# A change to a kernel

A Trainium2 kernel in Tile for eight cores. Each change is traced through the code before it is run; then its result is given, and at the end why.

## The inputs

From the reference program:

~~~python
kernel_name = 'mk_adaln_ffn_d1_seqx_r2_a36507'
~~~

The reference program's inputs, by name, type and shape, before any split over the cores:

~~~text
x: bfloat16 [4, 1024, 1024]
fside_BxSxS_0: bfloat16 [4, 1024, 1024]
cond_512: bfloat16 [4, 256]
L0_cond_w: bfloat16 [1024]
L0_cond_u: bfloat16 [1024]
L0_ffn_weight: bfloat16 [1024, 1024]
L0_ffn_bias: bfloat16 [1024]
~~~

## The kernel

This version passes the check below.

~~~python
from contextlib import ExitStack
from concourse import mybir, bass
from concourse.libnrt import PhysicalAddress, logical_to_physical_core_id, get_dma_mask_from_physical
from concourse.masks import make_identity
AF = mybir.ActivationFunctionType
OP = mybir.AluOpType
AX = mybir.AxisListType
ET = mybir.EngineType
BF = mybir.dt.bfloat16
F32 = mybir.dt.float32
CORES = ("core_a", "core_b", "hbm")
NB = 4
ORDER = """
c1 kca0 kcb0 eka0 cpe cw c2 ce cs ekb0 c3 cu wred wsg c7 wd
id0a0 ekva0 sd0a0 id0b0 ekvb0 sl2 wpe0 sd0b0 id10 wcp0 c4 sl0 wpe1 euk0 sd10 kc1
in00 kc2 wcp1 eukve0 c5 in10 c6 sn00 ent ek1 sn10 cde0 euk1 eukvo0 wbc ek2
ekm1 ekv2 euk2 cdo0 eukve1 ekv1 id01 lne0 eukvo2 id11 sd01 xb00 lno0 rqe0 cne0 xb10
sd11 rqo0 cno0 eukvo1 nme0 aek2 in01 nmo0 eukve2 in11 a2a0 sn01 tabS cde1 id02 sig0
cdo1 id12 g00 in02 sn11 sig1 g10 f0a0 sig2 sd02 f1a0 sig3 sd12 f0b0 tabE o00
f1b0 lne1 snd00 sn02 lno1 cne1 rqe1 nme1 cno1 xb02 rqo1 in12 nmo1 xb12 sl3 cde2
a2a1 sn12 cdo2 lne2 xb13 o10 lno2 g01 cne2 snd10 xb01 rqo2 cno2 kc3 rqe2 g11
nmo2 f0a1 ek3 nme2 xb03 a2a2 f0b1 ekv3 aek3 o01 xb11 f1a1 id03 euk3 id13 snd01
g12 f1b1 g02 in03 sd03 in13 o11 eukvo3 f0a2 snd11 sd13 f0b2 eukve3 sn03 cde3 o02
cdo3 lne3 snd02 f1xa2 sn13 rqe3 cne3 lno3 rqo3 cno3 nme3 f1xb2 nmo3 f1ya2 a2a3 o1x2
f1yb2 snd1x2 o1y2 snd1y2 g03 g13 wm f0xa3 f0xb3 f0ya3 o0x3 f0yb3 snd0x3 f1xa3 o0y3 f1xb3
snd0y3 f1ya3 o1x3 f1yb3 snd1x3 o1y3 snd1y3
""".split()
ENGINE = """
wred:S wsg:V sl2:S wcp0:V c4:G sl0:S wcp1:S eukve0:V eukvo0:G ekv2:V eukve1:G ekv1:V
eukvo2:V xb00:G xb10:G eukvo1:G eukve2:G id02:V id12:V g00:V g10:G xb02:G xb12:G sl3:S
xb13:G g01:V xb01:V g11:G xb03:G ekv3:V xb11:G id03:V id13:V g12:V g02:G eukvo3:G
eukve3:G g03:V g13:V
"""
EUK = 'dass'
INJ_DVE = '23'
K4 = True
XPE = ''
LATE = '123'
WARM = 8
PD = ''
Q2 = '1'
E30 = 10686474581524.463
def input_shard_spec():
    return {
        "x": (None, CORES, None),
        "fside_BxSxS_0": (None, None, CORES),
        "L0_cond_w": (CORES,),
        "L0_cond_u": (CORES,),
        "L0_ffn_weight": (CORES, None),
    }
def kernel(tc, ins, outs):
    nc = tc.nc
    V, S, G, T, SP = nc.vector, nc.scalar, nc.gpsimd, nc.tensor, nc.sync
    x, kv, cond = ins["x"], ins["fside_BxSxS_0"], ins["cond_512"]
    w, u = ins["L0_cond_w"], ins["L0_cond_u"]
    wt, bias = ins["L0_ffn_weight"], ins["L0_ffn_bias"]
    out = outs[0]
    groups = [list(range(8))]
    with (
        tc.sbuf_pool(name="const", bufs=1) as cp,
        tc.sbuf_pool(name="work", bufs=2) as wp,
        tc.psum_pool(name="ptr", bufs=2) as ptr,
        tc.psum_pool(name="pu", bufs=2) as pu,
        tc.psum_pool(name="pf", bufs=2) as pf,
        tc.psum_pool(name="po", bufs=2) as po,
    ):
        wall = cp.tile([128, 8, 1024], BF, name="wall")
        arecv = [cp.tile([128, 8, 128], BF, name=f"arecv{b}") for b in range(NB)]
        quarters = {"2": Q2, "3": "01"}
        names = [
            [f"{h}{q}" for h in "01" for q in ("xy" if h in quarters.get(str(b), "") else " ")] for b in range(NB)
        ]
        names = [[nm.strip() for nm in ns] for ns in names]
        pieces = [
            [(512 * int(nm[0]) + 256 * (nm[1:] == "y"), 256 if nm[1:] else 512) for nm in ns] for ns in names
        ]
        orecv = [
            [cp.tile([128, 7, n], BF, name=f"orecv{b}_{lo}") for lo, n in pieces[b]] for b in range(NB)
        ]
        vts = [cp.tile([128, 2, n], BF, name=f"vt{i}") for i, n in enumerate((512, 512, 1024))]
        vt = [vts[0][:, :, :], vts[1][:, :, :], vts[2][:, :, 0:512], vts[2][:, :, 512:1024]]
        xt = [cp.tile([128, 8, 128], BF, name=f"xt{b}") for b in range(NB)]
        xrow = [cp.tile([128, 1024], BF, name=f"xrow{b}") for b in range(NB)]
        wsb = wp.tile([128, 1024], BF, name="wsb", tag="at")
        condr = cp.tile([NB, 256], BF, name="condr")
        wu = cp.tile([128, 2], BF, name="wu")
        biasb = cp.tile([128, 1024], BF, name="biasb")
        def load_xrow(b):
            SP.dma_start(out=xrow[b][:], in_=x[b])
        with tc.manual_schedule(engines={ET.SP, ET.Activation}):
            SP.dma_start(out=condr[:], in_=cond[:, :])
            for i, (lo, n) in enumerate(((0, 1), (1, 1), (2, 2))):
                SP.dma_start_transpose(out=vts[i][:], in_=kv[lo : lo + n].rearrange("b (m e) c -> (b m) (e c)", e=2))
            for b in range(NB):
                if str(b) not in XPE:
                    SP.dma_start_transpose(out=xt[b][:], in_=x[b])
            S.preload_act_table_set("natural_log_exp_and_others")
            S.dma_start(out=wu[:, 0:1], in_=w[:].rearrange("(c o) -> c o", o=1))
            S.dma_start(out=wu[:, 1:2], in_=u[:].rearrange("(c o) -> c o", o=1))
            S.dma_start(out=wsb[:], in_=wt[:, :])
            for b in map(int, XPE):
                load_xrow(b)
            SP.dma_start(out=biasb[:], in_=bias[:].rearrange("(o f) -> o f", o=1).broadcast_to([128, 1024]))
            for b in range(NB):
                if str(b) not in XPE + LATE:
                    load_xrow(b)
        pid = SP.partition_id()
        ident = cp.tile([128, 128], BF, name="ident")
        make_identity(nc, ident[:])
        def small(name, n=NB, p=128):
            return cp.tile([p, n], F32, name=name)
        ones, sums, sdiag = small("ones", 128, NB), small("sums", 1, NB), small("sdiag", NB, NB)
        tf, dec, dec2, fac, lnfac, cap, lnf, lna = (small(n) for n in ("tf", "dec", "dec2", "fac", "lnfac", "cap", "lnf", "lna"))
        half1, slackb, uf, eu, kcap, ew, e1, tiny, thirty, lnhalf, asum, al2 = (
            small(n, 1) for n in ("half1", "slackb", "uf", "eu", "kcap", "ew", "e1", "tiny", "thirty", "lnhalf", "asum", "al2")
        )
        diag = [cp.tile([128, 128], BF, name=f"diag{b}") for b in range(NB)]
        power = [ident, diag[0]] + [cp.tile([128, 128], BF, name=f"power{i}") for i in (2, 3) if K4]
        dec4 = small("dec4")
        sgn = wp.tile([128, 1024], BF, name="sgn", tag="euk")
        wdiag = cp.tile([128, 128], BF, name="wdiag")
        wmine = cp.tile([128, 1024], BF, name="wmine")
        dummy = cp.tile([128, 256], BF, name="dummy")
        xb = [[cp.tile([128, 512], F32, name=f"xb{b}{h}") for h in range(2)] for b in range(NB)]
        aek = {}
        for b in map(int, INJ_DVE):
            aek[b] = [cp.tile([128, 513], BF, name=f"aek{b}{e}") for e in range(2)]
            G.memset(aek[b][0][:, 512:513], 0.0)
            G.memset(aek[b][1][:, 0:1], 0.0)
        engine = {n: {"S": S, "V": V, "G": G}[e] for n, e in (p.split(":") for p in ENGINE.split())}
        st = [dict(v=vt[b]) for b in range(NB)]
        g = {}
        ops = {}
        with (
            tc.manual_schedule(engines={ET.Activation, ET.PE, ET.DVE, ET.Pool, ET.SP}),
            ExitStack() as stack,
        ):
            def ent():
                cc = g["cc"] = stack.enter_context(
                    tc.collective(
                        replica_groups=groups,
                        shared_outs=[wall[:]] + [t[:] for t in arecv] + [t[:] for ts in orecv for t in ts],
                        sems=1 + NB + sum(len(p) for p in pieces) + 3,
                    )
                )
                g["sw"], g["sa"], g["so"], g["loc"] = cc.sems[0], cc.sems[1 : 1 + NB], cc.sems[1 + NB : -3], cc.sems[-3:]
            sent = []
            def warm(n, pool=po, **kw):
                ps = pool.tile([128, 512], F32, **kw) if kw else pool.tile([128, 512], F32, name="pout")
                for _ in range(n):
                    T.matmul(ps[:, 0:256], dummy[:, 0:128], dummy[:], start=True, stop=True)
            def c1():
                V.tensor_reduce(sums[:], condr[:], AX.X, OP.add)
                V.tensor_scalar(sdiag[:], ident[0:NB, 0:NB], sums[:, 0:1], None, OP.mult)
            def cpe():
                g["pc"] = pu.tile([128, NB], F32, name="pc", tag="u")
                T.matmul(g["pc"][:], ones[:], sdiag[:], start=True, stop=True)
            def cw():
                S.activation(ew[:], wu[:, 0:1], AF.Exp)
                S.activation(e1[:], ew[:], AF.Exp, scale=-1.0, bias=lnhalf[:, 0:1])
            def c2():
                V.tensor_scalar(tf[:], g["pc"][:], -1.0, 80.0, OP.mult, OP.min)
            def ce():
                S.activation(tf[:], tf[:], AF.Exp)
            def c3():
                V.tensor_scalar(tf[:], tf[:], 1.0, None, OP.add)
                V.reciprocal(tf[:], tf[:])
                V.tensor_scalar(dec[:], tf[:], 1.0, e1[:, 0:1], OP.add, OP.mult)
                V.tensor_scalar(diag[0][:], ident[:], dec[:, 0:1], None, OP.mult)
                V.tensor_tensor(dec2[:], dec[:], dec[:], OP.mult)
                if K4:
                    V.tensor_scalar(power[2][:], ident[:], dec2[:, 0:1], None, OP.mult)
                    V.tensor_scalar(power[3][:], ident[:], dec2[:, 0:1], dec[:, 0:1], OP.mult, OP.mult)
                    V.tensor_tensor(dec4[:], dec2[:], dec2[:], OP.mult)
            def cs():
                V.tensor_copy(uf[:], wu[:, 1:2])
                V.tensor_scalar(slackb[:], uf[:], -1.0, 30.0, OP.mult, OP.add)
                V.tensor_scalar(kcap[:], slackb[:], 30.0, 88.0, OP.max, OP.min)
            def cu():
                S.activation(eu[:], uf[:], AF.Exp)
            def c4():
                eng = engine["c4"]
                eng.tensor_scalar(fac[:], tf[:], 0.2, 0.8, OP.mult, OP.add)
                eng.tensor_scalar(cap[:], fac[:], 1e8, None, OP.mult)
                for b in range(1, NB):
                    eng.tensor_scalar(diag[b][:], ident[:], dec[:, b : b + 1], None, OP.mult)
            def c7():
                S.activation(lnf[:], tf[:], AF.Ln, scale=0.5, bias=half1[:, 0:1])
            def c6():
                V.tensor_scalar(lna[:], lnf[:], ew[:, 0:1], None, OP.subtract)
            def c5():
                S.activation(lnfac[:], fac[:], AF.Ln)
            def wred():
                if engine["wred"] is S:
                    S.activation(wmine[:], wsb[:], AF.Abs, accum_out=asum[:, 0:1])
                else:
                    V.tensor_reduce(asum[:], wsb[:], AX.X, OP.add, apply_absolute_value=True)
            def wsg():
                engine["wsg"].tensor_scalar(sgn[:], wsb[:], 0.0, 0.5, OP.is_ge, OP.subtract)
            def wd():
                V.tensor_scalar(al2[:], asum[:], 2.0 / 1024.0, None, OP.mult)
                V.tensor_scalar(wdiag[:], ident[:], al2[:, 0:1], None, OP.mult)
            def wpe(h):
                g[h] = po.tile([128, 512], F32, name="pout")
                for i in range(4):
                    cb = h * 4 + i
                    T.matmul(g[h][:, i * 128 : (i + 1) * 128], sgn[:, cb * 128 : (cb + 1) * 128], wdiag[:], start=True, stop=True)
            def wcp(h):
                cols = slice(h * 512, (h + 1) * 512)
                if engine[f"wcp{h}"] is S:
                    S.activation(wmine[:, cols], g[h][:], AF.Copy)
                else:
                    V.tensor_copy(wmine[:, cols], g[h][:])
            def wbc():
                cc = g["cc"]
                inc = cc.remote_dma_broadcast_einops(wall[:], wmine[:], remote_sem=g["sw"], repeat="R p f -> S p R f")
                cc.wait_inc(g["sw"], inc, acquire=[wall[:]])
            def sig_t(b):
                pt = st[b]["sigt"] = ptr.tile([128, 8, 128], BF, name="pt")
                for j in range(8):
                    T.transpose(pt[:, j, :], xrow[b][:, j * 128 : (j + 1) * 128], ident[:])
            def sigmoid(b):
                S.activation(xt[b][:], st[b]["sigt"][:] if str(b) in XPE else xt[b][:], AF.Sigmoid)
            def kc0(h):
                kc = st[0][f"kc{h}"] = cp.tile([128, 2, 256], BF, name=f"kc0{h}")
                V.tensor_scalar(kc[:], vt[0][:, :, 256 * h : 256 * h + 256], 30.0, None, OP.min)
            def ek0(h):
                ek = st[0][f"ek{h}"] = cp.tile([128, 2, 256], BF, name=f"ek0{h}")
                S.activation(ek[:], st[0][f"kc{h}"][:], AF.Exp)
            def ekv0(h):
                if h == 0:
                    st[0]["ekv"] = wp.tile([128, 2, 512], BF, name="ekv", bufs=3)
                cols = slice(256 * h, 256 * h + 256)
                V.tensor_tensor(st[0]["ekv"][:, :, cols], st[0][f"ek{h}"][:], st[0]["v"][:, :, cols], OP.mult)
            def id00(h):
                ea, eb = st[0]["ek0"], st[0].get("ek1")
                up = st[0][f"ud0{h}"] = pu.tile([128, 512], F32, name="up", tag="u")
                cur = ea if h == 0 else eb
                T.matmul(up[:, 0:256], ident[:], cur[:, 0, :], start=True, stop=False)
                if h == 1:
                    T.matmul(up[:, 0:1], diag[0][:], ea[:, 1, 255:256], start=False, stop=False)
                T.matmul(up[:, 1:256], diag[0][:], cur[:, 1, 0:255], start=False, stop=True)
            def sd00(h):
                a2 = dec2[:, 0:1].broadcast_to([128, 256])
                if h == 0:
                    st[0]["rd0"] = wp.tile([128, 512], BF, name="rd0")
                res = st[0]["rd0"]
                cols = slice(256 * h, 256 * h + 256)
                V.tensor_tensor_scan(
                    res[:, cols], a2, st[0][f"ud0{h}"][:, 0:256], 0.0 if h == 0 else res[:, 255:256], OP.mult, OP.add
                )
            def id10():
                ea, eb = st[0]["ek0"], st[0]["ek1"]
                up = st[0]["ud1"] = pu.tile([128, 512], F32, name="up", tag="u")
                T.matmul(up[:, 0:256], ident[:], ea[:, 1, :], start=True, stop=False)
                T.matmul(up[:, 256:512], ident[:], eb[:, 1, :], start=False, stop=False)
                T.matmul(up[:, 0:255], diag[0][:], ea[:, 0, 1:256], start=False, stop=False)
                T.matmul(up[:, 255:511], diag[0][:], eb[:, 0, :], start=False, stop=True)
            def by4(t):
                return [t[:, r % 2, r // 2 :: 2] for r in range(4)]
            def mac(out_ap, i, src, start=False, stop=False):
                T.matmul(out_ap, power[i][:], src, start=start, stop=stop)
            def k4_id00(h):
                xs = by4(st[0][f"ek{h}"])
                up = st[0][f"ud0{h}"] = pu.tile([128, 512], F32, name="up", tag="u")
                mac(up[:, 0:128], 0, xs[0], start=True)
                if h == 1:
                    before = by4(st[0]["ek0"])
                    for i in (1, 2, 3):
                        mac(up[:, 0:1], i, before[4 - i][:, 127:128])
                for i in (1, 2, 3):
                    mac(up[:, 1:128], i, xs[4 - i][:, 0:127], stop=i == 3)
            def k4_sd00(h):
                if h == 0:
                    st[0]["rd0"] = wp.tile([128, 512], BF, name="rd0")
                res = st[0]["rd0"]
                V.tensor_tensor_scan(
                    res[:, 128 * h : 128 * h + 128],
                    dec4[:, 0:1].broadcast_to([128, 128]),
                    st[0][f"ud0{h}"][:, 0:128],
                    0.0 if h == 0 else res[:, 127:128],
                    OP.mult,
                    OP.add,
                )
            def k4_id10():
                xa, xc = by4(st[0]["ek0"]), by4(st[0]["ek1"])
                up = st[0]["ud1"] = pu.tile([128, 512], F32, name="up", tag="u")
                mac(up[:, 0:128], 0, xa[3], start=True)
                mac(up[:, 128:256], 0, xc[3])
                for i in (1, 2, 3):
                    mac(up[:, 0:127], i, xa[i - 1][:, 1:128])
                    mac(up[:, 127:255], i, xc[i - 1], stop=i == 3)
            def k4_inject(back):
                xs = by4(st[0]["ekv"])
                up = st[0][f"un{back}"] = pu.tile([128, 512], F32, name="up", tag="u")
                mac(up[:, 0:256], 0, xs[3 if back else 0], start=True)
                for i in (1, 2, 3):
                    if back:
                        mac(up[:, 0:255], i, xs[i - 1][:, 1:256], stop=i == 3)
                    else:
                        mac(up[:, 1:256], i, xs[4 - i][:, 0:255], stop=i == 3)
            def k4_scan(nm, back):
                res = st[0][f"r{nm}{back}"] = wp.tile([128, 512], BF, name=f"r{nm}{back}")
                step = -1 if back else 1
                V.tensor_tensor_scan(
                    res[:, 0:256][:, ::step],
                    dec4[:, 0:1].broadcast_to([128, 256]),
                    st[0][f"u{nm}{back}"][:, 0:256][:, ::step],
                    0.0,
                    OP.mult,
                    OP.add,
                )
            def k4_combine(nm, e):
                ctr = st[0]["euk"][:, e, :] if nm == "d" else st[0][f"eukv{e}"][:]
                ps = st[0][f"c{nm}{e}"] = pf.tile([128, 512], F32, name="ps", tag="f")
                mac(ps[:], 0, ctr, start=True)
                for r in (e, e + 2):
                    o = ps[:, r // 2 :: 2]
                    for i in (1, 2):
                        if nm == "n":
                            mac(o, abs(r - i), by4(st[0]["ekv"])[i])
                        else:
                            mac(o[:, 0:128], abs(r - i), by4(st[0]["ek0"])[i])
                            mac(o[:, 128:256], abs(r - i), by4(st[0]["ek1"])[i])
                    mac(o, r, st[0][f"r{nm}0"][:, 0:256])
                    mac(o, 3 - r, st[0][f"r{nm}1"][:, 0:256], stop=r == e + 2)
            def front_kc(b):
                st[b]["kc"] = wp.tile([128, 2, 512], BF, name="kc")
                V.tensor_scalar(st[b]["kc"][:], st[b]["v"][:], kcap[:, 0:1] if EUK[b] == "a" else 30.0, None, OP.min)
            def front_ek(b):
                st[b]["ek"] = st[b]["E"] = wp.tile([128, 2, 512], BF, name="E")
                S.activation(st[b]["ek"][:], st[b]["kc"][:], AF.Exp)
            def front_ekm(b):
                st[b]["ek"] = wp.tile([128, 2, 512], BF, name="ekm", bufs=1)
                V.tensor_scalar(st[b]["ek"][:], st[b]["E"][:], E30, None, OP.min)
            def front_aek(b):
                S.activation(aek[b][0][:, 0:512], st[b]["kc"][:, 0, :], AF.Exp, bias=lna[:, b : b + 1])
                S.activation(aek[b][1][:, 1:513], st[b]["kc"][:, 1, :], AF.Exp, bias=lna[:, b : b + 1])
            def front_ekv(b):
                st[b]["ekv"] = wp.tile([128, 2, 512], BF, name="ekv", bufs=3)
                engine[f"ekv{b}"].tensor_tensor(st[b]["ekv"][:], st[b]["ek"][:], st[b]["v"][:], OP.mult)
            def front_sl(b):
                st[b]["sl"] = wp.tile([128, 2, 512], F32, name="slack", bufs=2)
                if engine[f"sl{b}"] is V:
                    V.tensor_scalar(st[b]["sl"][:], st[b]["v"][:], uf[:, 0:1], 30.0, OP.add, OP.min)
                else:
                    S.activation(st[b]["sl"][:], st[b]["v"][:], AF.Relu, scale=-1.0, bias=slackb[:, 0:1])
            def front_euk(b):
                st[b]["euk"] = wp.tile([128, 2, 512], BF, name="euk", tag="euk")
                if EUK[b] == "a":
                    V.tensor_scalar(st[b]["euk"][:], st[b]["E"][:], eu[:, 0:1], E30, OP.mult, OP.min)
                elif engine[f"sl{b}"] is V:
                    S.activation(st[b]["euk"][:], st[b]["sl"][:], AF.Exp)
                else:
                    S.activation(st[b]["euk"][:], st[b]["sl"][:], AF.Exp, scale=-1.0, bias=thirty[:, 0:1])
            def front_eukv(b, e):
                st[b][f"eukv{e}"] = wp.tile([128, 512], BF, name=f"eukv{e}")
                engine[f"eukv{'eo'[e]}{b}"].tensor_tensor(st[b][f"eukv{e}"][:], st[b]["euk"][:, e, :], st[b]["v"][:, e, :], OP.mult)
            SRC = {"d": "ek", "n": "ekv"}
            def inject(b, nm, back):
                if b == 0 and (nm == "d" or K4):
                    return (k4_id10() if K4 else id10()) if nm == "d" else k4_inject(back)
                d, src = diag[b][:], st[b][SRC[nm]]
                if nm == "d" and b in aek:
                    up = st[b][f"u{nm}{back}"] = wp.tile([128, 512], BF, name=f"ub{back}")
                    eng = engine[f"id{back}{b}"]
                    if back:
                        eng.tensor_tensor(up[:], src[:, 1, :], aek[b][0][:, 1:513], OP.add)
                    else:
                        eng.tensor_tensor(up[:], src[:, 0, :], aek[b][1][:, 0:512], OP.add)
                    return
                up = pu.tile([128, 512], F32, name="up", tag="u")
                if not back:
                    T.matmul(up[:], ident[:], src[:, 0, :], start=True, stop=False)
                    T.matmul(up[:, 1:512], d, src[:, 1, 0:511], start=False, stop=True)
                else:
                    T.matmul(up[:], ident[:], src[:, 1, :], start=True, stop=False)
                    T.matmul(up[:, 0:511], d, src[:, 0, 1:512], start=False, stop=True)
                st[b][f"u{nm}{back}"] = up
            def scan(b, nm, back):
                if b == 0 and K4:
                    return k4_scan(nm, back)
                a2 = dec2[:, b : b + 1].broadcast_to([128, 512])
                up = st[b][f"u{nm}{back}"]
                res = wp.tile([128, 512], BF, name=f"r{nm}{back}")
                if not back:
                    V.tensor_tensor_scan(res[:], a2, up[:], 0.0, OP.mult, OP.add)
                else:
                    V.tensor_tensor_scan(res[:, ::-1], a2, up[:, ::-1], 0.0, OP.mult, OP.add)
                st[b][f"r{nm}{back}"] = res
            def combine(b, nm, e):
                if b == 0 and K4:
                    return k4_combine(nm, e)
                d = diag[b][:]
                ctr = st[b]["euk"][:, e, :] if nm == "d" else st[b][f"eukv{e}"][:]
                fe, bo = st[b][f"r{nm}0"], st[b][f"r{nm}1"]
                onto = nm == "d" and str(b) in PD
                if onto:
                    ps = st[b][f"pd{e}"]
                else:
                    ps = pf.tile([128, 512], F32, name="ps", tag="f")
                    T.matmul(ps[:], ident[:], ctr, start=True, stop=False)
                T.matmul(ps[:], d if e else ident[:], fe[:], start=False, stop=False, skip_group_check=onto)
                T.matmul(ps[:], ident[:] if e else d, bo[:], start=False, stop=True, skip_group_check=onto)
                st[b][f"c{nm}{e}"] = ps
            def centre(b, e):
                ps = st[b][f"pd{e}"] = pf.tile([128, 512], F32, name="ps", tag="f")
                src = st[b]["sl"][:, e, :]
                if engine[f"sl{b}"] is V:
                    S.activation(ps[:], src, AF.Exp)
                else:
                    S.activation(ps[:], src, AF.Exp, scale=-1.0, bias=thirty[:, 0:1])
            def ln(b, e):
                st[b][f"ln{e}"] = wp.tile([128, 512], F32, name=f"ln{e}", bufs=1)
                S.activation(st[b][f"ln{e}"][:], st[b][f"cd{e}"][:], AF.Ln, bias=tiny[:, 0:1])
            def rq(b, e):
                st[b][f"rq{e}"] = wp.tile([128, 512], BF, name=f"rq{e}")
                S.activation(st[b][f"rq{e}"][:], st[b][f"ln{e}"][:], AF.Exp, scale=-1.0, bias=lnfac[:, b : b + 1])
            def num(b, e):
                if "at" not in st[b]:
                    st[b]["at"] = wp.tile([128, 8, 128], BF, name="at", tag="at")
                atv = st[b]["at"][:].rearrange("c s q -> c (s q)").rearrange("c (m e) -> c e m", e=2)
                V.scalar_tensor_tensor(atv[:, e, :], st[b][f"rq{e}"][:], cap[:, b : b + 1], st[b][f"cn{e}"][:], OP.min, OP.mult)
            def a2a(b):
                cc, sa = g["cc"], g["sa"]
                inc = cc.remote_dma_broadcast_einops(arecv[b][:], st[b]["at"][:], remote_sem=sa[b], rearrange="R p S q -> S p R q")
                cc.wait_inc(sa[b], inc, acquire=[arecv[b][:]])
                if b == 0:
                    for c in map(int, LATE):
                        G.memset(xrow[c][0:1, 0:1], 0.0)
                        load_xrow(c)
            def xbias(b, h):
                cols = slice(h * 512, (h + 1) * 512)
                engine[f"xb{h}{b}"].tensor_tensor(xb[b][h][:], xrow[b][:, cols], biasb[:, cols], OP.add)
            def gate(b, h):
                st[b][f"am{h}"] = wp.tile([128, 4, 128], BF, name=f"am{h}")
                blk = slice(4 * h, 4 * h + 4)
                engine[f"g{h}{b}"].tensor_tensor(st[b][f"am{h}"][:], arecv[b][:, blk, :], xt[b][:, blk, :], OP.mult)
            def ffn(b, i, part):
                lo, n = pieces[b][i]
                if part == 0:
                    st[b][f"po{i}"] = po.tile([128, 512], F32, name="pout")
                for r in range(4 * part, 4 * part + 4):
                    T.matmul(
                        st[b][f"po{i}"][:, 0:n],
                        st[b][f"am{part}"][:, r % 4, :],
                        wall[:, lo // 128 : (lo + n) // 128, r * 128 : (r + 1) * 128],
                        start=r == 0,
                        stop=r == 7,
                    )
            def ffn_out(b, i):
                lo, n = pieces[b][i]
                h, c = lo // 512, lo % 512
                ob = st[b][f"ob{i}"] = cp.tile([128, n], BF, name=f"ob{b}_{i}")
                V.tensor_tensor(ob[:], st[b][f"po{i}"][:, 0:n], xb[b][h][:, c : c + n], OP.add)
            def send(b, i):
                lo, n = pieces[b][i]
                cc, so, loc = g["cc"], g["so"], g["loc"]
                k = len(sent)
                sem, ob, dst_t = so[sum(len(p) for p in pieces[:b]) + i], st[b][f"ob{i}"], orecv[b][i]
                for arm in tc.SwitchCoreId([ET.Pool], n=128):
                    rank = arm.logical % 8
                    base = arm.logical - rank
                    node = arm.node_id_4
                    if rank == 0:
                        inc = 0
                        for r in range(1, 8):
                            src = logical_to_physical_core_id(base + r, node)
                            inc += bin(get_dma_mask_from_physical(src, arm.pa.phys)).count("1")
                        cc.wait_entry_barrier(synchronizes=[])
                        cc.wait_inc(sem, inc, acquire=[dst_t[:]])
                    else:
                        dst = PhysicalAddress.from_phys(logical_to_physical_core_id(base, node), node_id=node)
                        mask = get_dma_mask_from_physical(arm.pa.phys, dst.phys)
                        if k >= 3:
                            settle(k - 3, mask)
                        cc.remote_dma(
                            dst_t[:, rank - 1, :],
                            ob[:],
                            remote_sem=sem,
                            pid=dst.pnc,
                            routing_id=dst.rid,
                            dma_engine_mask=mask,
                            local_sem=loc[k % 3],
                        )
                sent.append(ob)
                ov = out[b].rearrange("(r q) o -> q r o", q=128)[:, :, lo : lo + n]
                with tc.If(pid == 0):
                    SP.dma_start(out=ov[:, 0, :], in_=ob[:])
                    SP.dma_start(out=ov[:, 1:8, :], in_=dst_t[:])
            def settle(k, mask):
                g["cc"].wait_inc(g["loc"][k % 3], bin(mask).count("1"), block_collective=True)
            def settle_all():
                for arm in tc.SwitchCoreId([ET.Pool], n=128):
                    rank = arm.logical % 8
                    if rank:
                        dst = PhysicalAddress.from_phys(
                            logical_to_physical_core_id(arm.logical - rank, arm.node_id_4), node_id=arm.node_id_4
                        )
                        mask = get_dma_mask_from_physical(arm.pa.phys, dst.phys)
                        for k in range(len(sent) - 3, len(sent)):
                            settle(k, mask)
            for f in (c1, cpe, cw, c2, ce, c3, cs, cu, c4, c5, c6, c7, wred, wsg, wd, wbc, ent):
                ops[f.__name__] = f
            ops["wm"] = lambda: warm(WARM, pu, name="up", tag="u")
            ops["tabS"] = lambda: S.preload_act_table_set("sigmoid_and_others")
            ops["tabE"] = lambda: S.preload_act_table_set("natural_log_exp_and_others")
            def add(name, f, *args):
                ops[name] = lambda: f(*args)
            for h in range(2):
                add(f"wpe{h}", wpe, h)
                add(f"wcp{h}", wcp, h)
                for nm, f in (("kc", kc0), ("ek", ek0), ("ekv", ekv0), ("id0", k4_id00 if K4 else id00), ("sd0", k4_sd00 if K4 else sd00)):
                    add(f"{nm}{'ab'[h]}0", f, h)
            for b in range(NB):
                for nm, f in (
                    ("kc", front_kc), ("ek", front_ek), ("ekv", front_ekv),
                    ("ekm", front_ekm), ("aek", front_aek), ("sl", front_sl), ("euk", front_euk), ("X", sig_t), ("sig", sigmoid), ("a2a", a2a),
                ):
                    add(f"{nm}{b}", f, b)
                for h in range(2):
                    e = "eo"[h]
                    for nm in "dn":
                        add(f"i{nm}{h}{b}", inject, b, nm, h)
                        add(f"s{nm}{h}{b}", scan, b, nm, h)
                        add(f"c{nm}{e}{b}", combine, b, nm, h)
                    for nm, f in (("eukv", front_eukv), ("ln", ln), ("rq", rq), ("nm", num)):
                        add(f"{nm}{e}{b}", f, b, h)
                    for nm, f in (("g", gate), ("xb", xbias)):
                        add(f"{nm}{h}{b}", f, b, h)
                    add(f"pd{e}{b}", centre, b, h)
                for i, nm in enumerate(names[b]):
                    add(f"o{nm}{b}", ffn_out, b, i)
                    add(f"snd{nm}{b}", send, b, i)
                    add(f"f{nm}a{b}", ffn, b, i, 0)
                    add(f"f{nm}b{b}", ffn, b, i, 1)
            V.memset(dummy[:], 0.0)
            V.memset(lnhalf[:], -0.6931471805599453)
            V.memset(tiny[:], 1e-19)
            V.memset(half1[:], 0.5)
            V.memset(thirty[:], 30.0)
            V.memset(ones[:], 1.0)
            warm(14)
            for name in ORDER:
                ops[name]()
            settle_all()
~~~

## The check

Each version is built for the chip and then run in the instruction-level simulator with its race detector on. The run must end, and the outputs must be finite and agree with the reference within bounds. A version can fail by a data race, a semaphore race, a deadlock, NaN or inf, wrong values, a read of memory that it has not written, or a refusal by the build. The simulator fills memory that was never written with NaN and refuses most reads of bytes that still belong to an earlier tile. Tile gives a tile its slot at its first write; tiles of one tag take their slots in the order in which the code first writes them, while other ready work may be reordered; a deadlock over slots is found when the kernel is built. The race detector takes semaphore waits and drains, with what follows from them, as order. Queue order serves between TensorE's matmuls and transposes, except in the row-tile case below; on another engine it does not order a compute instruction's write after an earlier compute instruction's read, whatever the distance. It also counts as data races, when nothing orders them, two engines on one PSUM bank and 32-partition quadrant, reads included; two matmuls from different row tiles of one tiling mode into one bank and quadrant; and two Pool instructions in which different Q7 cores both read or both write the same 16 partitions, the cores being counted from each operand's start partition. A wait on an engine's compute instruction covers its earlier compute instructions. Most reads of SBUF or PSUM bytes last written under another tensor's name are refused, padding included.

## Change 1, to the kernel above

~~~diff
--- before.py
+++ after.py
@@ -11,32 +11,32 @@
 CORES = ("core_a", "core_b", "hbm")
 NB = 4
 ORDER = """
-c1 kca0 kcb0 eka0 cpe cw c2 ce cs ekb0 c3 cu wred wsg c7 wd
-id0a0 ekva0 sd0a0 id0b0 ekvb0 sl2 wpe0 sd0b0 id10 wcp0 c4 sl0 wpe1 euk0 sd10 kc1
-in00 kc2 wcp1 eukve0 c5 in10 c6 sn00 ent ek1 sn10 cde0 euk1 eukvo0 wbc ek2
-ekm1 ekv2 euk2 cdo0 eukve1 ekv1 id01 lne0 eukvo2 id11 sd01 xb00 lno0 rqe0 cne0 xb10
-sd11 rqo0 cno0 eukvo1 nme0 aek2 in01 nmo0 eukve2 in11 a2a0 sn01 tabS cde1 id02 sig0
-cdo1 id12 g00 in02 sn11 sig1 g10 f0a0 sig2 sd02 f1a0 sig3 sd12 f0b0 tabE o00
-f1b0 lne1 snd00 sn02 lno1 cne1 rqe1 nme1 cno1 xb02 rqo1 in12 nmo1 xb12 sl3 cde2
-a2a1 sn12 cdo2 lne2 xb13 o10 lno2 g01 cne2 snd10 xb01 rqo2 cno2 kc3 rqe2 g11
-nmo2 f0a1 ek3 nme2 xb03 a2a2 f0b1 ekv3 aek3 o01 xb11 f1a1 id03 euk3 id13 snd01
-g12 f1b1 g02 in03 sd03 in13 o11 eukvo3 f0a2 snd11 sd13 f0b2 eukve3 sn03 cde3 o02
-cdo3 lne3 snd02 f1xa2 sn13 rqe3 cne3 lno3 rqo3 cno3 nme3 f1xb2 nmo3 f1ya2 a2a3 o1x2
-f1yb2 snd1x2 o1y2 snd1y2 g03 g13 wm f0xa3 f0xb3 f0ya3 o0x3 f0yb3 snd0x3 f1xa3 o0y3 f1xb3
-snd0y3 f1ya3 o1x3 f1yb3 snd1x3 o1y3 snd1y3
+c1 kca0 cpe cw c2 kcb0 ce cs eka0 ekb0 c3 sl0 wred wsg id0a0 ekva0
+sd0a0 id0b0 c7 wd sl2 ekvb0 id10 sd0b0 c4 wpe0 sd10 cu c5 wpe1 wcp0 euk0
+in00 kc1 ent kc2 wcp1 in10 kc3 sn00 eukvo0 wbc ek1 cde0 sn10 ekm1 ek2 eukve0
+cdo0 euk1 eukvo1 lne0 eukve1 c6 rqe0 id01 lno0 xb12 id11 ekv2 sd01 cne0 rqo0 ekv1
+aek2 sd11 cno0 tabS nme0 in01 nmo0 xb03 in11 a2a0 sig0 sn01 X2 X3 xb02 sig1
+sn11 cde1 sig3 g00 cdo1 g10 id02 sig2 sd02 f0a0 id12 tabE f0b0 xb00 lne1 xb10
+o00 f1a0 rqe1 snd00 sd12 lno1 cne1 rqo1 cno1 nme1 xb01 euk2 f1b0 nmo1 xb11 a2a1
+eukvo2 o10 ek3 cde2 ekv3 cdo2 snd10 aek3 eukve2 in02 g01 lno2 in12 g11 sn02 rqo2
+lne2 f0a1 sn12 rqe2 f0b1 id03 o01 sl3 cne2 id13 snd01 cno2 euk3 nme2 f1a1 nmo2
+a2a2 sd03 f1b1 eukvo3 o11 in03 in13 g02 snd11 sd13 f0a2 g12 sn03 cde3 eukve3 f0b2
+sn13 lne3 rqe3 cdo3 o02 cne3 xb13 snd02 lno3 cno3 rqo3 nme3 f1xa2 nmo3 f1xb2 a2a3
+f1ya2 o1x2 f1yb2 snd1x2 g03 o1y2 wm f0xa3 g13 snd1y2 f0ya3 f0xb3 f0yb3 o0x3 o0y3 snd0x3
+f1xa3 snd0y3 f1ya3 f1yb3 f1xb3 o1y3 o1x3 snd1x3 snd1y3
 """.split()
 ENGINE = """
-wred:S wsg:V sl2:S wcp0:V c4:G sl0:S wcp1:S eukve0:V eukvo0:G ekv2:V eukve1:G ekv1:V
-eukvo2:V xb00:G xb10:G eukvo1:G eukve2:G id02:V id12:V g00:V g10:G xb02:G xb12:G sl3:S
-xb13:G g01:V xb01:V g11:G xb03:G ekv3:V xb11:G id03:V id13:V g12:V g02:G eukvo3:G
-eukve3:G g03:V g13:V
+sl0:S wred:S wsg:V sl2:S c4:G wcp0:V wcp1:S eukvo0:G eukve0:G eukvo1:V eukve1:V xb12:V
+ekv2:G ekv1:G xb03:G xb02:G g00:V g10:G id02:V id12:G xb00:V xb10:G xb01:G xb11:G
+eukvo2:V ekv3:V eukve2:V g01:V g11:G id03:V sl3:S id13:V eukvo3:G g02:V g12:G eukve3:G
+xb13:V g03:V g13:G
 """
 EUK = 'dass'
 INJ_DVE = '23'
 K4 = True
-XPE = ''
-LATE = '123'
-WARM = 8
+XPE = '23'
+LATE = '01'
+WARM = 3
 PD = ''
 Q2 = '1'
 E30 = 10686474581524.463
~~~

### Trace

1. Hunks in the diff's order.
- `ORDER`: all operations reordered. `X2`, `X3` are added. It touches rotating tags, among them `kc`, `E`, `euk`, `at`, `ekv`, `r*`, `am*`, PSUM tags `u`, `f`, `pout`.
- `ENGINE`: moves `eukve0`, `ekv2`, `ekv1`, `id12`, `xb01`, `g12`, `g13` to Pool and `eukvo1`, `xb12`, `xb00`, `xb13` and others to DVE.
- `XPE = '23'`: `xt[2]`, `xt[3]` come from `sig_t` through pool `ptr`.
- `LATE = '01'`: `xrow[0]`, `xrow[1]` load inside `a2a(0)`.
- `WARM = 3`: fewer dummy matmuls.

2. Order names. Does every name resolve, and is each operation kept? `X2` maps to `sig_t` by `("X", sig_t)`. Every engine lookup has an entry: eight `eukv`, eight `xb`, eight `g`, four `id`, `ekv1` to `ekv3`, `sl0`, `sl2`, `sl3`, `c4`, `wred`, `wsg`, `wcp0`, `wcp1`. `sl1` is never looked up, because `EUK[1]` is 'a' and `front_euk` branches first. Lookups close.

3. XPE. `pt` is `[128, 8, 128]` BF: 8*128*2 = 2048 bytes, one bank. Banks: `ptr` 2, `pu` 2, `pf` 2, `po` 2, total 8 of 8. It fits. Each transpose writes 128 contiguous bf16 elements from a 256-byte offset, so every pair is an aligned word; the PSUM page of the Trainium skill says such elements land at their own addresses. It also says a transpose clears the bank's bits and overwrites, so eight of them in one bank lose nothing. `pt[p,j,q] = xrow[q, j*128+p]` is the layout `dma_start_transpose` gave. Output dtype equals input dtype.

4. Who writes `xrow[2]`, `xrow[3]`? `for b in map(int, XPE): load_xrow(b)` runs in the first block, ahead of `X2`, `X3`, `xb12`, `xb03`. `sig3`, `sig2` follow both X operations and read `st[b]["sigt"]`, as ScalarE may read bf16 from PSUM. With LATE '01', batches 0 and 1 load in `a2a0`; the readers `xb00`, `xb10`, `xb01`, `xb11` all come after `a2a0`. The Pool memset touches one element and the DMA rewrites it. All four rows are loaded exactly once.

5. Read before write along the new order. `cs` precedes `sl0` (`slackb`) and `kc1` (`kcap`). `c3` precedes `id0a0`. `wred` precedes `wd`, then `wpe0`. `c4` precedes `c5`. `c7` precedes `c6`, which precedes `aek2`. `cu` precedes `euk1`. `aek2` precedes `id02`; `aek3` precedes `id03`. `ekm1` precedes `id01` and `ekv1`. `eukve0` precedes `cne0`; `eukve2` precedes `cne2`; `eukve3` precedes `cne3`. `xb00` precedes `o00`, `xb13` precedes `o1x3`. `g00` comes after `a2a0` and `sig0`; `g03` after `a2a3`. No missing producer.

6. Tag `kc`, bufs 2. Tiles `kc1`, `kc2`, `kc3` are now written before `ek1`. Does `kc3` wait for ever? It needs the slot of `kc1`, whose only reader is `ek1` on ScalarE, later in the code. The wait sits on DVE, so it fails only if `ek1` depends on DVE work at or after `kc3`. ScalarE before `ek1`: `c5` (from Pool `c4`), `euk0` (from `sl0`), `wcp1`. `wcp1` needs `wpe1` on TensorE, which needs `sgn` and `wdiag`, both DVE work before `kc3`, plus a `pout` slot held by the initial warm-up tile. TensorE before `wpe1`: `id10` needs `sd0a0` done, also earlier. `ek1` takes the first `E` slot. No path passes through `kc3`. ScalarE runs its own stream, so `ek1` frees the slot and DVE goes on. This is an acyclic forward wait, and later DVE work (`sn00`) only queues behind it.

7. Other SBUF tags. `E`: `ek3` needs `E1`, read by `ekm1` and `euk1` long before. `euk`: sgn, 0, 1, 2, 3; `euk1` follows `wpe1`, `euk2` follows `cdo0`, `euk3` follows `cdo1`. `ekv` (3 bufs) in order 0, 2, 1, 3: `ekv3` follows `cno0`. `at`: `nme1` follows `wsg`, `nme2` follows `a2a0`, `nme3` follows `a2a1`. `slack`: `sl3` follows `euk0`. `ln0`, `ln1` have one buffer: `lne1` after `rqe0`, `lno1` after `rqo0`, `lne2` after `rqe1`, `lno3` after `rqo2`. `am0`: `g02` after `f1a0`, `g03` after `f1a1`; `am1`: `g12` after `f1b0`, `g13` after `f1b1`. `rd1`: `sd12` after `cdo0`, `sd13` after `cdo1`. Every release lies ahead of its taker.

8. PSUM tag `u`: pc, ud0a, ud0b, ud1, in00, in10, id01, id11, in01, in11, in02, and so on. `id10` after `sd0a0`; `in10` after `sd10`; `id11` after `sn10`; `in11` after `sd11`; `in12` after `sn11`; `in13` after `sn12`. Tag `f`: `cne0` after `lne0`, `cno0` after `lno0`, `cde1` after `nme0`, `cne2` after `lne2` and `lno2`, `cdo3` after `nmo2`, `cno3` after `lno3`. Tag `pout`: `f1a0` after `wcp1`, `f0a1` after `o00`, `f1ya2` after `o02`, `f0ya3` after `o1y2`, `f1ya3` after `o0y3`. At the end `f1yb3` precedes `f1xb3`, but the two groups own separate banks, so neither `start` clears the other.

9. Pool operands. `id12` on Pool writes `ub1` from `wp` (SBUF) and reads `E2` and `aek`; `g12`, `g13` read `arecv` and `xt`; `xb01` reads `xrow` and `biasb`. No PSUM operand. All start at partition 0, so each Q7 core keeps its own 16 partitions.

10. Collective. `ent` now precedes `wcp1`, but `wbc` still follows it and reads `wmine` after both copies. The send sequence is 00, 10, 01, 11, 02, 1x2, 1y2, 0x3, 0y3, 1x3, 1y3, the same as before, so `k % 3` and `settle(k - 3, mask)` pair the same semaphores. Rank 0's Pool wait at `snd00` needs the others' `snd00`, which rest on `a2a0`, already issued by rank 0. No cross-core cycle.

11. Tables: between `tabS` and `tabE` only the four sigmoids run on ScalarE; `aek2` is before and `lne1` after. SBUF allocations are unchanged.

12. Forecast: a pass. The riskiest new access is the write of `kc3` into the slot of `kc1` ahead of `ek1`; it closes by `S.activation(st[b]["ek"][:], st[b]["kc"][:], AF.Exp)` on ScalarE, which waits for nothing behind `kc3`. The remaining doubt is whether the builder's manual schedule lets ScalarE advance past a stalled DVE; if not, a deadlock at build would come first.

Verdict before the run: it passes the check (chance of passing: 81 in 100).

### Result

The version passed the check.

## Why change 1 passed

A near version deadlocked:

~~~text
concourse.bass_interp.DeadlockException: Deadlock detected!
Tile E_362 (needed by I-363, InstActivation from kernel.py::332) is waiting for a slot of tag 'E' (without tag= or offset=, a tile's tag is its name) of pool 'work' (bufs=2); all of that tag's slots are held by E_328, E_341.
Tile up_408 (needed by I-409, InstMatmult from kernel.py::377) is waiting for a slot of tag 'u' of pool 'pu' (bufs=2); all of that tag's slots are held by up_368, up_377.
If the tiles on a line above must be live at the same time, raise bufs= for their tag or give some of them another tag.
[cut]
~~~

From that version to this one:

~~~diff
--- before.py
+++ after.py
@@ -12,29 +12,29 @@
 NB = 4
 ORDER = """
-c1 kca0 cpe cw c2 kcb0 ce cs eka0 ekb0 c3 sl0 c7 kc1 cu id0a0
-ekva0 ekvb0 sd0a0 id0b0 sd0b0 wred wd kc2 c4 id10 kc3 euk0 c5 wsg in00 c6
-wpe1 ek1 sd10 eukvo0 wpe0 sn00 ek2 ekm1 cde0 eukve0 wcp1 ek3 wcp0 ent in10 lne0
-ekv3 id01 aek2 euk1 wbc eukvo1 sn10 cdo0 rqe0 sd01 id11 lno0 xb10 ekv1 rqo0 cne0
-xb00 eukve1 tabS in01 nme0 sig0 cno0 sd11 ekv2 sig2 nmo0 in11 a2a0 id02 cde1 sig1
-id12 sn01 cdo1 sig3 in02 g00 tabE g10 sn11 f0a0 lne1 f0b0 rqe1 sd02 lno1 cne1
-o00 rqo1 cno1 snd00 nme1 f1a0 sl2 nmo1 xb11 a2a1 sd12 f1b0 euk2 xb01 eukve2 in12
-aek3 o10 g11 snd10 cde2 g01 lne2 cdo2 sn02 id03 rqe2 f0a1 sn12 lno2 id13 rqo2
-f0b1 sd03 cne2 eukvo2 sl3 o01 cno2 snd01 nme2 euk3 f1a1 nmo2 eukve3 sd13 f1b1 a2a2
-o11 in03 xb13 cde3 eukvo3 snd11 g02 in13 g12 lne3 sn03 xb02 f0a2 rqe3 f0b2 sn13
-xb12 cdo3 o02 cne3 xb03 snd02 lno3 cno3 rqo3 nme3 f1xa2 nmo3 f1xb2 a2a3 f1ya2 o1x2
-f1yb2 snd1x2 g03 o1y2 wm f0xa3 g13 snd1y2 f0ya3 f0xb3 f0yb3 o0x3 o0y3 snd0x3 f1xa3 snd0y3
-f1ya3 f1xb3 f1yb3 o1x3 o1y3 snd1x3 snd1y3
+c1 kca0 cpe cw c2 kcb0 ce cs eka0 ekb0 c3 sl0 wred wsg id0a0 ekva0
+sd0a0 id0b0 c7 wd sl2 ekvb0 id10 sd0b0 c4 wpe0 sd10 cu c5 wpe1 wcp0 euk0
+in00 kc1 ent kc2 wcp1 in10 kc3 sn00 eukvo0 wbc ek1 cde0 sn10 ekm1 ek2 eukve0
+cdo0 euk1 eukvo1 lne0 eukve1 c6 rqe0 id01 lno0 xb12 id11 ekv2 sd01 cne0 rqo0 ekv1
+aek2 sd11 cno0 tabS nme0 in01 nmo0 xb03 in11 a2a0 sig0 sn01 X2 X3 xb02 sig1
+sn11 cde1 sig3 g00 cdo1 g10 id02 sig2 sd02 f0a0 id12 tabE f0b0 xb00 lne1 xb10
+o00 f1a0 rqe1 snd00 sd12 lno1 cne1 rqo1 cno1 nme1 xb01 euk2 f1b0 nmo1 xb11 a2a1
+eukvo2 o10 ek3 cde2 ekv3 cdo2 snd10 aek3 eukve2 in02 g01 lno2 in12 g11 sn02 rqo2
+lne2 f0a1 sn12 rqe2 f0b1 id03 o01 sl3 cne2 id13 snd01 cno2 euk3 nme2 f1a1 nmo2
+a2a2 sd03 f1b1 eukvo3 o11 in03 in13 g02 snd11 sd13 f0a2 g12 sn03 cde3 eukve3 f0b2
+sn13 lne3 rqe3 cdo3 o02 cne3 xb13 snd02 lno3 cno3 rqo3 nme3 f1xa2 nmo3 f1xb2 a2a3
+f1ya2 o1x2 f1yb2 snd1x2 g03 o1y2 wm f0xa3 g13 snd1y2 f0ya3 f0xb3 f0yb3 o0x3 o0y3 snd0x3
+f1xa3 snd0y3 f1ya3 f1yb3 f1xb3 o1y3 o1x3 snd1x3 snd1y3
 """.split()
 ENGINE = """
-sl0:S wred:S c4:G wsg:V eukvo0:G eukve0:G wcp1:V wcp0:V ekv3:V eukvo1:V xb10:G ekv1:V
-xb00:G eukve1:V ekv2:G id02:V id12:G g00:V g10:G sl2:S xb11:G xb01:G eukve2:V g11:V
-g01:V id03:G id13:G eukvo2:G sl3:S eukve3:G xb13:G eukvo3:V g02:V g12:V xb02:G xb12:G
-xb03:V g03:V g13:G
+sl0:S wred:S wsg:V sl2:S c4:G wcp0:V wcp1:S eukvo0:G eukve0:G eukvo1:V eukve1:V xb12:V
+ekv2:G ekv1:G xb03:G xb02:G g00:V g10:G id02:V id12:G xb00:V xb10:G xb01:G xb11:G
+eukvo2:V ekv3:V eukve2:V g01:V g11:G id03:V sl3:S id13:V eukvo3:G g02:V g12:G eukve3:G
+xb13:V g03:V g13:G
 """
 EUK = 'dass'
 INJ_DVE = '23'
 K4 = True
-XPE = ''
-LATE = '123'
+XPE = '23'
+LATE = '01'
 WARM = 3
 PD = ''
~~~

The place most likely to break is tag `E` of pool `work` with its default two slots: `ek1`, `ek2` and `ek3` each write one tile there. `ek3` needs a free slot, and that of batch 1 is the first to come free. That tile's readers are `ekm1` and `euk1`; `EUK[1]` is 'a', so `front_euk` runs `V.tensor_scalar(st[b]["euk"][:], st[b]["E"][:], ...)` on DVE.

In the passing `ORDER`, `ekm1` and `euk1` both come long before `ek3`, and `ekv3:V` follows `ek3`. The slot is therefore released by DVE work that needs nothing from `ek3`.

The near version put `ek3` and `ekv3` before `euk1`, with `ekv3:V` and `euk1` both on DVE. `ekv3` needs the tile that `ek3` writes, `ek3` needs `euk1` to free a slot (or `id02` and `id12`, later still on DVE, to free that of batch 2), and `euk1` stands behind `ekv3`. The message shows this: E_362 waits while E_328 and E_341 hold both slots (likely batches 3, 1 and 2).

The `up_408` line is likely a consequence: `in10` and `id01` hold tag `u`, because `sn10` and `sd01` also stand behind `ekv3`, so `id11` cannot start.

The rule, from the message, the code's `manual_schedule` and the check's text: a slot is taken at first write, and where all of that tag's slots are held, the release of at least one of them must not stand behind a user of the waiting tile on an in-order engine.

On a chip. No chip run of this version is shown, and a pass in the simulator leaves that open.

The trace in hindsight. Step 7 decided it: "`ek3` needs `E1`, read by `ekm1` and `euk1` long before" names the tile's two readers; the near version had `ekm1` ahead of `ek3` and placed only `euk1` too late. Step 12 chose `kc3` as the riskiest write; step 6's argument for it holds, and the near version also wrote `kc3` ahead of `ek1` without `kc` appearing in the message.

Step 10 is false in "Rank 0's Pool wait at `snd00`": `cc.wait_inc(sem, inc, acquire=[dst_t[:]])` has no `block_collective=True`, so it executes nothing and holds no engine. Later accesses to `dst_t`, here the output DMA, wait.

The result settles step 12's doubt whether ScalarE can go on past a stalled DVE.

To carry over. When a hand-written order moves operations that share a rotating tag, list the readers of the tile whose slot is reused and check that none stands, on its engine's queue, behind an operation that needs the new tile.
